# A change to a kernel

A Trainium2 kernel in raw Bass. Each change is traced through the code before it is run; then its result is given, and at the end why.

## The kernel

This version passes the check below. Parts that the changes do not touch are left out, as marked.

~~~python
from contextlib import ExitStack
import concourse.bass as bass
from concourse import mybir
F32 = mybir.dt.float32
F32R = mybir.dt.float32r
BF16 = mybir.dt.bfloat16
I32 = mybir.dt.int32
U8 = mybir.dt.uint8
ALU = mybir.AluOpType
ACT = mybir.ActivationFunctionType
AX = mybir.AxisListType
P = 128
GT = 4
GW = GT * P
TOP_K = 8
CAP = 128
EPS = 1e-5
NEG = -3.0e38
WIN = 8
SOFTPLUS_CAP = 40.0
def wait(eng, sem, value):
    if not isinstance(value, int) or value > 0:
        eng.wait_ge(sem, value)
def run_passes(eng, n, body):
    body(0)
    if n > 2:
        with eng.Fori(1, n - 1) as i:
            body(i)
    if n > 1:
        body(n - 1)
def known(step):
    return isinstance(step, int)
def row_stats(dve, src, stats, mv):
    for j in range(GT):
        dve.bn_stats(stats[:, j, :], src[:, j, :])
    dve.drain()
    for j in range(GT):
        dve.bn_aggr(mv[:, j, 0:2], stats[:, j, :])
    dve.drain()
    return dve.tensor_scalar(mv[:, :, 2], mv[:, :, 1], EPS, None, ALU.add)
def rstd_of(pool, mv, minus_half, rstd):
    return pool.tensor_tensor(rstd[:, :], mv[:, :, 2], minus_half[:, :], ALU.pow)
def normalise(dve, src, xn, mv, rstd):
    for j in range(GT):
        last = dve.tensor_scalar(xn[:, j, :], src[:, j, :], mv[:, j, 0:1], rstd[:, j:j + 1],
                                 ALU.subtract, ALU.mult)
    return last
class Router:
    def __init__(self, sb, tag, E):
        self.logits = sb(tag + "logits", [P, GT, E], F32)
        self.top8 = sb(tag + "top8", [P, GT, TOP_K], F32)
        self.rest = sb(tag + "rest", [P, GT, E], F32)
        self.shifted = sb(tag + "shifted", [P, GT, E], F32)
        self.expd = sb(tag + "expd", [P, GT, E], F32)
        self.mask = sb(tag + "mask", [P, GT, E], F32)
        self.chosen = sb(tag + "chosen", [P, GT, E], BF16)
        self.total = sb(tag + "total", [P, GT], F32)
        self.table = sb(tag + "table", [P, GT, E + 2], F32)
    @staticmethod
    def flat(t):
        return t[:, :, :].rearrange("p j e -> p (j e)")
    def pick(self, dve, E):
# ... lines 63 to 73 left out
    def keep_stats(self, dve, E, mv, rstd):
        dve.tensor_copy(self.table[:, :, E], mv[:, :, 0])
        dve.tensor_copy(self.table[:, :, E + 1], rstd[:, :])
# ... lines 77 to 87 left out
def build_program(nc, x, moe_w, gate_t, w_in, w_out, w_x, w_dt, conv_w, conv_b, b_dt, out):
    B, L, D = x.shape
    T = B * L
    E = gate_t.shape[2]
    KD = D // P
    MC = w_out.shape[1]
    DI = MC * P
    R = w_dt.shape[0]
    IN = (moe_w.shape[2] // (2 * KD + D // P)) if D == 512 else 0
    KI = IN // P
    NG = L // GW
    STEPS = B * NG
    TAPS = conv_w.shape[2]
    PAST = TAPS - 1
    assert B == 2 and E == 64 and 4 * R == P and GT * E <= 512 and D == 512
    assert moe_w.shape[2] == 2 * KD * IN + KI * D
    x_rows = x.rearrange("b l d -> (b l) d")
    out_rows = out.rearrange("b l d -> (b l) d")
    x1 = nc.dram_tensor("x1", [T, D], F32, kind="Internal").ap()
    x2 = nc.dram_tensor("x2", [T, D], F32, kind="Internal").ap()
    tab1 = nc.dram_tensor("tab1", [T, E + 2], F32, kind="Internal").ap()
    tab2 = nc.dram_tensor("tab2", [T, E + 2], F32, kind="Internal").ap()
    def group(rows, b, i):
        g = rows.rearrange("(b g j p) n -> b g p j n", b=B, j=GT, p=P)
        if known(i):
            return g[b, i]
        return g[b, bass.ds(i, 1)].rearrange("g p j n -> p (g j) n")
    with ExitStack() as top:
        def top_sb(name, shape, dt):
            return top.enter_context(nc.sbuf_tensor(name, shape, dt))
        ident = top_sb("ident", [P, P], F32)
        minus_half = top_sb("minus_half", [P, GT], F32)
        win_bits = top_sb("win_bits", [P, P // WIN], BF16)
        gate_sb = top_sb("gate_sb", [P, KD, E], F32)
        windows = top_sb("windows", [P, L // WIN], F32)
        slot_token = top_sb("slot_token", [P, E], I32)
        constants(nc, ident, win_bits, minus_half, gate_sb, gate_t)
        first_routing(nc, top, x_rows, x1, tab1, group, NG, KD, E, D, ident, win_bits, minus_half, gate_sb, windows)
        with WeightRing(nc, moe_w, KD * IN, KI * D, "a") as ring:
            find_slots(nc, T, L, E, ident, windows, slot_token, ring, "a")
            experts(nc, x_rows, tab1, x1, ring, T, E, D, KD, IN, KI, ident, slot_token, "a")
        mixer(nc, x1, x2, out_rows, tab2, group, NG, KD, MC, R, PAST, E, D, L, w_in, w_out, w_x, w_dt,
              conv_w, conv_b, b_dt, ident, win_bits, minus_half, gate_sb, windows)
        with WeightRing(nc, moe_w, KD * IN, KI * D, "b") as ring:
            find_slots(nc, T, L, E, ident, windows, slot_token, ring, "b")
            experts(nc, x2, tab2, out_rows, ring, T, E, D, KD, IN, KI, ident, slot_token, "b")
def constants(nc, ident, win_bits, minus_half, gate_sb, gate_t):
    with ExitStack() as ctx:
        made = ctx.enter_context(nc.semaphore("ident_made"))
        loaded = ctx.enter_context(nc.semaphore("gate_loaded"))
        block = ctx.enter_context(nc.Block())
        @block.gpsimd
        def _(pool):
            pool.memset(ident[:, :], 0.0).then_inc(made, 1)
            pool.memset(win_bits[:, :], 0.0).then_inc(made, 1)
            pool.wait_ge(made, 2)
            pool.affine_select(out=ident[:, :], in_=ident[:, :], compare_op=ALU.not_equal, fill=1.0,
                               base=0, pattern=[[-1, P]], channel_multiplier=1).then_inc(made, 1)
            pool.memset(minus_half[:, :], -0.5).then_inc(made, 1)
            for t in range(WIN):
                pool.wait_ge(made, 4 + t)
                pool.affine_select(out=win_bits[:, :], in_=win_bits[:, :], compare_op=ALU.not_equal,
                                   fill=float(2 ** (WIN - 1 - t)), base=-t,
                                   pattern=[[-WIN, P // WIN]], channel_multiplier=1).then_inc(made, 1)
            pool.wait_ge(made, 4 + WIN)
        @block.sync
        def _(sp):
            sp.dma_start(gate_sb[:, :, :], gate_t).then_inc(loaded, 16)
            sp.wait_ge(loaded, 16)
def first_routing(nc, top, x_rows, x1, tab1, group, NG, KD, E, D, ident, win_bits, minus_half, gate_sb, windows):
    STEPS = 2 * NG
    with ExitStack() as ctx:
        def sb(name, shape, dt):
            return ctx.enter_context(nc.sbuf_tensor("r_" + name, shape, dt))
        def psum(name):
            return ctx.enter_context(nc.psum_tensor("r_" + name, [P, 512], F32))
        def sem(name):
            return ctx.enter_context(nc.semaphore("r_" + name))
        X = [sb(f"x{b}", [P, GT, D], F32) for b in range(2)]
        XN = [sb(f"xn{b}", [P, GT, D], F32) for b in range(2)]
        XT = [sb(f"xt{b}", [P, KD, GW], F32) for b in range(2)]
# ... lines 169 to 192 left out
        block = ctx.enter_context(nc.Block())
        def each(eng, body):
            def one_pass(i):
                for b in range(2):
                    body(i * 2 + b, i, b)
            run_passes(eng, NG, one_pass)
            one_pass(NG)
        def early(s):
            return known(s) and s < 2
        def over(s):
            return known(s) and s >= STEPS
        @block.sync
        def _(sp):
            for b in range(2):
                sp.dma_start(X[b][:, :, :], group(x_rows, b, 0)).then_inc(x_in[b], 16)
            def one_pass(i):
                for b in range(2):
                    sp.wait_ge(x_in[b], i * 16 + 16)
                    sp.dma_start(group(x1, b, i), X[b][:, :, :]).then_inc(x1_out[b], 16)
                if known(i) and i == NG - 1:
                    return
                for b in range(2):
                    sp.wait_ge(xn_made, (i * 2 + b + 1) * GT)
                    sp.wait_ge(x1_out[b], i * 16 + 16)
                    sp.dma_start(X[b][:, :, :], group(x_rows, b, i + 1)).then_inc(x_in[b], 16)
            run_passes(sp, NG, one_pass)
            for b in range(2):
                sp.wait_ge(x1_out[b], 16 * NG)
        @block.vector
        def _(dve):
            def body(s, i, b):
                r = rt[b]
                if not early(s):
                    dve.wait_ge(logits_done, s - 1)
                    dve.tensor_copy(r.flat(r.logits), logit_ps[b][:, 0:GT * E])\
                       .then_inc(logits_read, 1)
                    dve.drain()
                    wait(dve, table_out[b], (i - 1) * 16)
                    r.keep_stats(dve, E, mv[b], rstd[b])
                    r.pick(dve, E).then_inc(chosen_made, 1)
                if not over(s):
                    dve.wait_ge(x_in[b], i * 16 + 16)
                    row_stats(dve, X[b], stats, mv[b])
                    dve.tensor_scalar(neg_mean[b][:, :], mv[b][:, :, 0], -1.0, None, ALU.mult)\
                       .then_inc(var_made, 1)
                    dve.drain()
                if not early(s):
                    dve.wait_ge(exp_made, s - 1)
                    r.weigh(dve, E).then_inc(table_made, 1)
                    dve.wait_ge(chosen_turned, s - 1)
                    h = slice(64 * b, 64 * b + 64)
                    dve.tensor_copy(windows[h, bass.ds((i - 1) * (GW // WIN), GW // WIN)],
                                    chosen_ps[b][h, 0:GW // WIN])
            each(dve, body)
        @block.scalar
        def _(act):
            def body(s, i, b):
                if not early(s):
                    act.wait_ge(chosen_made, s - 1)
                    act.activation(rt[b].flat(rt[b].expd), rt[b].flat(rt[b].shifted), ACT.Exp)\
                       .then_inc(exp_made, 1)
                if over(s):
                    return
                act.wait_ge(shift_made, s + 1)
                for j in range(GT + 1):
                    if j < GT:
                        act.activation(XN[b][:, j, :], X[b][:, j, :], ACT.Identity,
                                       bias=shift[b][:, j:j + 1], scale=rstd[b][:, j:j + 1])\
                           .then_inc(xn_made, 1)
                    if j >= 1:
                        t = j - 1
                        act.wait_ge(turned, s * GT + t + 1)
                        act.activation(XT[b][:, :, t * P:(t + 1) * P],
                                       turn_ps[t % 2][:, :].rearrange("p (k t) -> p k t", k=KD),
                                       ACT.Copy).then_inc(xt_made, 1)
            each(act, body)
        @block.tensor
        def _(pe):
            def body(s, i, b):
                if not early(s):
                    pe.wait_ge(chosen_made, s - 1)
                    turn_mask(pe, chosen_ps[b], rt[b], win_bits, b).then_inc(chosen_turned, 1)
                if over(s):
                    return
                for j in range(GT + 1):
                    if j < GT:
                        pe.wait_ge(xn_made, s * GT + j + 1)
                        wait(pe, xt_made, s * GT + j - 1)
                        for k in range(KD):
                            mm = pe.transpose(turn_ps[j % 2][:, k * P:(k + 1) * P],
                                              XN[b][:, j, k * P:(k + 1) * P], ident[:, :])
                        mm.then_inc(turned, 1)
                    if j == 1 and not early(s):
                        pe.wait_ge(logits_read, s - 1)
                    if j >= 1:
                        pe.wait_ge(xt_made, s * GT + j)
                        mm = tile_logits(pe, logit_ps[b], XT[b], gate_sb, KD, E, j - 1)
                mm.then_inc(logits_done, 1)
            each(pe, body)
        @block.gpsimd
        def _(pool):
            def body(s, i, b):
                if not over(s):
                    pool.wait_ge(var_made, s + 1)
                    rstd_of(pool, mv[b], minus_half, rstd[b]).then_inc(rstd_made, 1)
                    pool.wait_ge(rstd_made, s + 1)
                    pool.tensor_tensor(shift[b][:, :], neg_mean[b][:, :], rstd[b][:, :], ALU.mult)\
                        .then_inc(shift_made, 1)
                if not early(s):
                    pool.wait_ge(table_made, s - 1)
                    pool.dma_start(group(tab1, b, i - 1), rt[b].table[:, :, :])\
                        .then_inc(table_out[b], 16)
            each(pool, body)
            for b in range(2):
                pool.wait_ge(table_out[b], 16 * NG)
def logits(pe, bank, xt, gate_sb, KD, E):
    for j in range(GT):
        mm = tile_logits(pe, bank, xt, gate_sb, KD, E, j)
    return mm
def tile_logits(pe, bank, xt, gate_sb, KD, E, j):
    for k in range(KD):
        mm = pe.matmul(bank[:, j * E:(j + 1) * E], xt[:, k, j * P:(j + 1) * P], gate_sb[:, k, :],
                       start=(k == 0), stop=(k == KD - 1))
    return mm
def turn_mask(pe, bank, router, win_bits, b):
    n = P // WIN
    for j in range(GT):
        mm = pe.matmul(bank[64 * b:64 * b + 64, j * n:(j + 1) * n], router.chosen[:, j, :],
                       win_bits[:, :], start=True, stop=True)
    return mm
RING = 4
class WeightRing(ExitStack):
    def __init__(self, nc, moe_w, GU, DN, tag):
        super().__init__()
        self.moe_w = moe_w
        self.parts = ((0, GU), (GU, GU), (2 * GU, DN))
        self.W = [self.enter_context(nc.sbuf_tensor(f"m{tag}_w{k}", [P, 2 * GU + DN], F32))
                  for k in range(RING)]
        self.landed = [[self.enter_context(nc.semaphore(f"m{tag}_{name}_in{k}")) for k in range(RING)]
                       for name in ("gate", "up", "down")]
    def load(self, sp, e, k, part):
        at, n = self.parts[part]
        rows = self.moe_w[e] if known(e) else \
            self.moe_w[bass.ds(e, 1)].rearrange("a p n -> p (a n)")
        sp.dma_start(self.W[k][:, at:at + n], rows[:, at:at + n]).then_inc(self.landed[part][k], 16)
def find_slots(nc, T, L, E, ident, windows, slot_token, ring, tag):
    LW, NW = L // WIN, T // WIN
    bits = 2 ** WIN
    flag = 2 * bits * NW
    assert LW >= CAP and 2 * flag <= 2 ** 24 and NW & (NW - 1) == 0
    with ExitStack() as ctx:
        def sb(name, shape, dt):
            return ctx.enter_context(nc.sbuf_tensor(f"f{tag}_{name}", shape, dt))
        def sem(name):
            return ctx.enter_context(nc.semaphore(f"f{tag}_{name}"))
# ... lines 348 to 355 left out
        keys = sb("keys", [P, CAP, WIN], F32)
        best = sb("best", [P, CAP], F32)
        both = sb("both", [E, 2 * CAP], F32)
        final = sb("final", [E, CAP], F32)
        raised = sb("raised", [P, E], F32)
        turned_ps = ctx.enter_context(nc.psum_tensor(f"f{tag}_turned", [P, E], F32))
        numbered = sem("numbered")
        final_made = sem("final_made")
        final_turned = sem("final_turned")
        block = ctx.enter_context(nc.Block())
        @block.sync
        def _(sp):
            for k in range(RING):
                for part in range(3):
                    ring.load(sp, k, k, part)
        @block.gpsimd
        def _(pool):
            for b in range(2):
                pool.iota(number[64 * b:64 * b + 64, :], [[-bits, LW]], base=bits * (NW - b * LW),
                          channel_multiplier=0).then_inc(numbered, 1)
            pool.wait_ge(numbered, 2)
            pool.iota(back[:, :], [[-1, WIN]], base=0, channel_multiplier=0).then_inc(numbered, 1)
        @block.vector
        def _(dve):
            def take(keys, best, n):
                for r in range(n // TOP_K):
                    eight = best[:, r * TOP_K:(r + 1) * TOP_K]
                    rest = keys[:, r * TOP_K:]
                    dve.max(eight, rest)
                    dve.drain()
                    dve.match_replace(rest, eight, rest, 0.0)
                    dve.drain()
            dve.tensor_scalar(flags[:, :], windows[:, :], 0.0, float(flag), ALU.is_gt, ALU.mult)
            dve.wait_ge(numbered, 3)
            dve.scalar_tensor_tensor(out=win_keys[:, :], in0=windows[:, :], scalar=1.0,
                                     in1=number[:, :], op0=ALU.mult, op1=ALU.add)
            dve.drain()
            dve.tensor_tensor(win_keys[:, :], win_keys[:, :], flags[:, :], ALU.add)
            dve.drain()
            take(win_keys[:, :], best_win[:, :], CAP)
            dve.tensor_copy(packed[:, :], best_win[:, :])
            dve.drain()
            shift = WIN - (WIN.bit_length() - 1)
            dve.tensor_scalar(first[:, :], packed[:, :], shift, 2 * T - WIN,
                              ALU.logical_shift_right, ALU.bitwise_and)
            for t in range(WIN):
                dve.tensor_scalar(bit[:, :, t], packed[:, :], WIN - 1 - t, 1,
                                  ALU.logical_shift_right, ALU.bitwise_and)
            dve.drain()
            for t in range(WIN):
                dve.scalar_tensor_tensor(out=keys[:, :, t], in0=bit[:, :, t], scalar=float(T),
                                         in1=first[:, :], op0=ALU.mult, op1=ALU.add)
            dve.drain()
            dve.tensor_tensor(keys[:, :, :], keys[:, :, :],
                              back[:, :].rearrange("p (a t) -> p a t", a=1)
                              .broadcast_to([P, CAP, WIN]), ALU.add)
            dve.drain()
            take(keys[:, :, :].rearrange("p c t -> p (c t)"), best[:, :], CAP)
            for b in range(2):
                dve.tensor_copy(both[:, b * CAP:(b + 1) * CAP], best[64 * b:64 * b + 64, :])
            dve.drain()
            take(both[:, :], final[:, :], CAP)
            dve.drain().then_inc(final_made, 1)
            dve.wait_ge(final_turned, 1)
            dve.tensor_scalar(raised[:, :], turned_ps[:, :], float(T), float(T), ALU.is_gt, ALU.mult)
            dve.drain()
            dve.tensor_tensor(raised[:, :], raised[:, :], turned_ps[:, :], ALU.subtract)
            dve.drain()
            dve.tensor_scalar(slot_token[:, :], raised[:, :], float(T), None, ALU.add)
        @block.tensor
        def _(pe):
            pe.wait_ge(final_made, 1)
            pe.transpose(turned_ps[:, :], final[:, :], ident[0:E, 0:E]).then_inc(final_turned, 1)
def experts(nc, src, table, dst, ring, T, E, D, KD, IN, KI, ident, slot_token, tag):
    GU = KD * IN
    with ExitStack() as ctx:
        def sb(name, shape, dt):
            return ctx.enter_context(nc.sbuf_tensor(f"m{tag}_{name}", shape, dt))
        def psum(name, n):
            return ctx.enter_context(nc.psum_tensor(f"m{tag}_{name}", [P, n], F32))
        def sem(name):
            return ctx.enter_context(nc.semaphore(f"m{tag}_{name}"))
        W = ring.W
        XG = [sb(f"xg{k}", [P, D], F32) for k in range(RING)]
# ... lines 440 to 444 left out
        XN = [sb(f"xn{k}", [P, D], F32) for k in range(2)]
        XT = [sb(f"xt{k}", [P, KD, P], F32) for k in range(2)]
# ... lines 447 to 474 left out
        block = ctx.enter_context(nc.Block())
        def each(eng, body):
            def one_pass(i):
                for k in range(RING):
                    body(i, k, i * RING + k)
            run_passes(eng, E // RING, one_pass)
        def beyond(e):
            return known(e) and e >= E
        @block.sync
        def _(sp):
            def body(i, k, e):
                if known(i) and i == 0:
                    return
                for part, done in enumerate((gate_done, up_done, down_done)):
                    sp.wait_ge(done, e - RING + 1)
                    ring.load(sp, e, k, part)
            each(sp, body)
        @block.gpsimd
        def _(pool):
            def hold(e, k, which):
                wait(pool, held, 2 * (e - RING) + which + 1)
                at = slice(2 * k + which, 2 * k + which + 1)
                pool.tensor_tensor(mark[:, at], zero[:, :], zero[:, :], ALU.add).then_inc(held, 1)
            def fetch(e, k):
                wait(pool, xn_made, e - RING + 1)
                pool.tensor_copy(fetched[k][:, :], slot_token[:, bass.ds(e, 1)]).then_inc(indexed, 1)
                pool.wait_ge(indexed, e + 1)
                hold(e, k, 0)
                for rows, there, landed in ((XG[k], src, rows_in[k]), (tab[k], table, tab_in[k])):
                    pool.indirect_dma_start(
                        out=rows[:, :], out_offset=None, in_=there,
                        in_offset=bass.IndirectOffsetOnAxis(ap=fetched[k][:, :], axis=0))\
                        .then_inc(landed, 16)
            pool.memset(zero[:, :], 0.0).then_inc(zeroed, 1)
            pool.wait_ge(zeroed, 1)
            for e in range(RING - 1):
                fetch(e, e)
            def body(i, k, e):
                pool.tensor_copy(stored[k][:, :], slot_token[:, bass.ds(e, 1)]).then_inc(stored_made, 1)
                if not beyond(e + RING - 1):
                    fetch(e + RING - 1, (k + RING - 1) % RING)
                pool.wait_ge(stored_made, e + 1)
                wait(pool, added, e * 16)
                pool.wait_ge(result_made, e + 1)
                hold(e, k, 1)
                pool.indirect_dma_start(
                    out=dst, out_offset=bass.IndirectOffsetOnAxis(ap=stored[k][:, :], axis=0),
                    in_=result[k % 2][:, :], in_offset=None, compute_op=ALU.add).then_inc(added, 16)
            each(pool, body)
            pool.wait_ge(added, 16 * E)
        @block.vector
        def _(dve):
            def norm(i, e, k):
                dve.wait_ge(rows_in[k], i * 16 + 16)
                wait(dve, x_turned, e - 1)
                dve.wait_ge(tab_in[k], i * 16 + 16)
                dve.tensor_scalar(XN[k % 2][:, :], XG[k][:, :], tab[k][:, E:E + 1],
                                  tab[k][:, E + 1:E + 2], ALU.subtract, ALU.mult).then_inc(xn_made, 1)
            def mul(e, k):
                dve.wait_ge(act_made, e + 1)
                dve.wait_ge(up_done, e + 1)
                dve.tensor_tensor(gu[k % 2][:, :], act_g[k % 2][:, :], up_ps[:, :], ALU.mult)\
                   .then_inc(gu_made, 1)
            norm(0, 0, 0)
            norm(0, 1, 1)
            mul(0, 0)
            def body(i, k, e):
                if not beyond(e + 2):
                    norm(i + (k + 2) // RING, e + 2, (k + 2) % RING)
                if not beyond(e + 1):
                    mul(e + 1, k + 1)
                dve.wait_ge(down_done, e + 1)
                wait(dve, added, (e - 1) * 16)
                dve.tensor_scalar(result[k % 2][:, :], down_ps[k % 2][:, :],
                                  tab[k][:, bass.ds(e, 1)], None, ALU.mult).then_inc(result_made, 1)
            each(dve, body)
        @block.scalar
        def _(act):
            def copy_xt(e, k):
                act.wait_ge(x_turned, e + 1)
                act.activation(XT[k % 2][:, :, :].rearrange("p k c -> p (k c)"), x_ps[:, :], ACT.Copy)\
                   .then_inc(xt_made, 1)
            def silu(e, k):
                act.wait_ge(gate_done, e + 1)
                act.activation(act_g[k % 2][:, :], gate_ps[:, :], ACT.Silu).then_inc(act_made, 1)
            copy_xt(0, 0)
            silu(0, 0)
            copy_xt(1, 1)
            def body(i, k, e):
                if not beyond(e + 1):
                    silu(e + 1, k + 1)
                act.wait_ge(gu_turned, e + 1)
                act.activation(guT[k % 2][:, :, :].rearrange("p k c -> p (k c)"), gu_ps[:, :], ACT.Copy)\
                   .then_inc(guT_made, 1)
                if not beyond(e + 2):
                    copy_xt(e + 2, k)
            each(act, body)
        @block.tensor
        def _(pe):
            def turn_x(e, k):
                pe.wait_ge(xn_made, e + 1)
                for c in range(KD):
                    mm = pe.transpose(x_ps[:, c * P:(c + 1) * P], XN[k % 2][:, c * P:(c + 1) * P],
                                      ident[:, :])
                mm.then_inc(x_turned, 1)
            def project(bank, k, part):
                w = W[k % RING]
                for c in range(KD):
                    at = part * GU + c * IN
                    mm = pe.matmul(bank[:, :], XT[k % 2][:, c, :], w[:, at:at + IN],
                                   start=(c == 0), stop=(c == KD - 1))
                return mm
            def gate(i, e, k):
                pe.wait_ge(gate_in[k % RING], i * 16 + 16)
                pe.wait_ge(xt_made, e + 1)
                wait(pe, act_made, e)
                project(gate_ps, k, 0).then_inc(gate_done, 1)
            def up(i, e, k):
                pe.wait_ge(up_in[k % RING], i * 16 + 16)
                project(up_ps, k, 1).then_inc(up_done, 1)
            turn_x(0, 0)
            gate(0, 0, 0)
            up(0, 0, 0)
            turn_x(1, 1)
            def body(i, k, e):
                if not beyond(e + 1):
                    gate(i + (k + 1) // RING, e + 1, k + 1)
                pe.wait_ge(gu_made, e + 1)
                for c in range(KI):
                    mm = pe.transpose(gu_ps[:, c * P:(c + 1) * P], gu[k % 2][:, c * P:(c + 1) * P],
                                      ident[:, :])
                mm.then_inc(gu_turned, 1)
                if not beyond(e + 1):
                    up(i + (k + 1) // RING, e + 1, k + 1)
                if not beyond(e + 2):
                    turn_x(e + 2, k)
                pe.wait_ge(guT_made, e + 1)
                pe.wait_ge(down_in[k], i * 16 + 16)
                wait(pe, result_made, e - 1)
                for c in range(KI):
                    at = 2 * GU + c * D
                    mm = pe.matmul(down_ps[k % 2][:, :], guT[k % 2][:, c, :], W[k][:, at:at + D],
                                   start=(c == 0), stop=(c == KI - 1))
                mm.then_inc(down_done, 1)
            each(pe, body)
def mixer(nc, x1, x2, out_rows, tab2, group, NG, KD, MC, R, PAST, E, D, L, w_in, w_out, w_x, w_dt,
          conv_w, conv_b, b_dt, ident, win_bits, minus_half, gate_sb, windows):
    STEPS = 2 * NG
    DI = MC * P
    XT_TURNS = (1, 3, 4, 5)
    assert len(XT_TURNS) == KD
    with ExitStack() as ctx:
        def sb(name, shape, dt):
            return ctx.enter_context(nc.sbuf_tensor("c_" + name, shape, dt))
        def psum(name):
            return ctx.enter_context(nc.psum_tensor("c_" + name, [P, GW], F32))
        def sem(name):
            return ctx.enter_context(nc.semaphore("c_" + name))
        w_in_hi = sb("w_in_hi", [P, KD, 2 * DI], F32R)
        w_in_lo = sb("w_in_lo", [P, KD, 2 * DI], F32R)
        w_out_hi = sb("w_out_hi", [P, MC, D], F32R)
        w_out_lo = sb("w_out_lo", [P, MC, D], F32R)
        w_x_hi = sb("w_x_hi", [P, MC, P], F32R)
        w_x_lo = sb("w_x_lo", [P, MC, P], F32R)
        w_dt_parts = sb("w_dt_parts", [P, DI], F32R)
        taps = sb("taps", [P, MC, PAST + 1], F32)
        conv_bias = sb("conv_bias", [P, MC], F32)
        dt_bias = sb("dt_bias", [P, MC], F32)
        X = [sb(f"x{b}", [P, GT, D], F32) for b in range(2)]
        XN = sb("xn", [P, GT, D], F32)
        xt_hi = sb("xt_hi", [P, KD, GW], F32R)
        xt_lo = sb("xt_lo", [P, KD, GW], F32R)
        x2t = sb("x2t", [P, KD, GW], F32)
        gated = sb("gated", [P, MC, GW], F32)
# ... lines 649 to 654 left out
        dt_parts = sb("dt_parts", [P, GW], F32R)
        past = [sb(f"past{b}", [P, MC, PAST], F32) for b in range(2)]
        stats = sb("stats", [P, GT, 6], F32)
        mv, mv2 = (sb(f"mv{n}", [P, GT, 3], F32) for n in (1, 2))
        rstd, rstd2 = (sb(f"rstd{n}", [P, GT], F32) for n in (1, 2))
        router = Router(sb, "rt_", E)
        x_in = [sem(f"x_in{b}") for b in range(2)]
        with ExitStack() as prep:
            flat = "p k n -> p (k n)"
            half = MC // 2
            assert 2 * DI == GT * D and half * D == GT * D and half * GW == GT * D
            stage = [XN[:, :, :].rearrange(flat), x2t[:, :, :].rearrange(flat)]
            stage += [gated[:, h * half:(h + 1) * half, :].rearrange(flat) for h in range(2)]
            S = len(stage)
            landed = [prep.enter_context(nc.semaphore(f"p_landed{k}")) for k in range(S)]
            small_in = prep.enter_context(nc.semaphore("p_small_in"))
            hi_made = prep.enter_context(nc.semaphore("p_hi_made"))
            lo_made = prep.enter_context(nc.semaphore("p_lo_made"))
            block = prep.enter_context(nc.Block())
            pieces = [(slice(0, 2 * DI), w_in[:, k, :], stage[k % S],
                       w_in_hi[:, k, :], w_in_lo[:, k, :]) for k in range(KD)]
            pieces += [(slice(0, half * D), w_out[:, h * half:(h + 1) * half, :].rearrange(flat),
                        stage[(KD + h) % S],
                        w_out_hi[:, h * half:(h + 1) * half, :].rearrange(flat),
                        w_out_lo[:, h * half:(h + 1) * half, :].rearrange(flat)) for h in range(2)]
            four = "p m (c r) -> p m c r"
            pieces += [(slice(0, MC * R), w_x.rearrange("p m r -> p (m r)"),
                        stage[len(pieces) % S][:, 0:MC * R]
                        .rearrange("p (m a r) -> p m a r", m=MC, a=1).broadcast_to([P, MC, 4, R]),
                        w_x_hi[:, :, :].rearrange(four, c=4), w_x_lo[:, :, :].rearrange(four, c=4))]
            N = len(pieces)
            dt_stage, dt_turn = stage[N % S], N // S
            @block.sync
            def _(sp):
                for n, (cols, src, _, _, _) in enumerate(pieces):
                    wait(sp, lo_made, n - S + 1)
                    sp.dma_start(stage[n % S][:, cols], src).then_inc(landed[n % S], 16)
                sp.wait_ge(lo_made, N - S + 1)
                for c in range(4):
                    sp.dma_start(dt_stage[c * R:(c + 1) * R, 0:DI], w_dt)\
                      .then_inc(landed[N % S], 16)
                for dst, src in ((taps, conv_w), (conv_bias, conv_b), (dt_bias, b_dt)):
                    sp.dma_start(dst[:], src).then_inc(small_in, 16)
                for b in range(2):
                    sp.dma_start(X[b][:, :, :], group(x1, b, 0)).then_inc(x_in[b], 16)
                sp.wait_ge(small_in, 48)
            @block.scalar
            def _(act):
                for n, (_, _, whole, hi, _) in enumerate(pieces):
                    act.wait_ge(landed[n % S], 16 * (n // S + 1))
                    act.activation(hi, whole, ACT.Copy).then_inc(hi_made, 1)
                act.wait_ge(landed[N % S], 16 * (dt_turn + 4))
                act.activation(w_dt_parts[:, :], dt_stage[:, 0:DI], ACT.Copy).then_inc(hi_made, 1)
            @block.vector
            def _(dve):
                for b in range(2):
                    dve.memset(past[b][:, :, :], 0.0)
                for n, (_, _, whole, hi, lo) in enumerate(pieces):
                    dve.wait_ge(hi_made, n + 1)
                    dve.tensor_tensor(lo, whole, hi, ALU.subtract).then_inc(lo_made, 1)
                dve.wait_ge(hi_made, N + 1)
                low = slice(2 * R, 4 * R)
                dve.tensor_tensor(w_dt_parts[low, :], dt_stage[low, 0:DI], w_dt_parts[low, :],
                                  ALU.subtract)
        chunk_ps = [psum(f"chunk{k}") for k in range(2)]
        dt_ps = psum("dt")
        v_ps = [dt_ps] + chunk_ps
        turn_ps = psum("turn")
        out_ps = [psum(f"out{j}") for j in range(GT)]
        var_made = sem("var_made")
        rstd_made = sem("rstd_made")
        xn_made = sem("xn_made")
        res_made = sem("res_made")
# ... lines 728 to 766 left out
        block = ctx.enter_context(nc.Block())
        def each(eng, body):
            def one_pass(i):
                for b in range(2):
                    body(i * 2 + b, i, b)
            run_passes(eng, NG, one_pass)
            body(STEPS, NG, 0)
        def first(s):
            return known(s) and s == 0
        def early(s):
            return known(s) and s < 2
        def over(s):
            return known(s) and s >= STEPS
        def before(i, b):
            return (i, 0) if b == 1 else (i - 1, 1)
        @block.sync
        def _(sp):
            def body(s, i, b):
                if not first(s):
                    pi, pb = before(i, b)
                    if not over(s + 1):
                        sp.wait_ge(xn2_made, s)
                        sp.wait_ge(x2_out[pb], pi * 32 + 32)
                        sp.dma_start(X[pb][:, :, :], group(x1, pb, pi + 1)).then_inc(x_in[pb], 16)
            each(sp, body)
            for b in range(2):
                sp.wait_ge(x2_out[b], 32 * NG)
            sp.wait_ge(table_out, 16 * STEPS)
        def norm1(dve, s, i, b):
            dve.wait_ge(x_in[b], i * 16 + 16)
            row_stats(dve, X[b], stats, mv).then_inc(var_made, 1)
            dve.drain()
            dve.wait_ge(rstd_made, s + 1)
            normalise(dve, X[b], XN, mv, rstd).then_inc(xn_made, 1)
        def low_xt(dve, s, k):
            dve.wait_ge(xt_hi_made, s * KD + k + 1)
            dve.tensor_tensor(xt_lo[:, k, :], turn_ps[:, :], xt_hi[:, k, :], ALU.subtract)\
               .then_inc(xt_made, 1)
        @block.vector
        def _(dve):
# ... lines 807 to 809 left out
            def take_past(c, m, b):
                wait(dve, conv_made, c - 1)
                dve.tensor_copy(xs[m % 2][:, 0:PAST], past[b][:, m, :]).then_inc(past_in, 1)
            def convolve(c, m, b):
                t = temp[m % 2][:, :]
# ... lines 815 to 825 left out
            def cap(v, m):
                dve.wait_ge(v_done, v + 1)
                if m >= 4:
                    dve.wait_ge(y_made, v - 3)
                dve.tensor_scalar(chain[m % 4][:, :], v_ps[m % 3][:, :], dt_bias[:, m:m + 1],
                                  SOFTPLUS_CAP, ALU.add, ALU.min).then_inc(v_capped, 1)
            def softplus(v, m):
# ... lines 833 to 837 left out
                dve.wait_ge(gate_made, v + 1)
                dve.tensor_tensor(gated[:, m, :], gated[:, m, :], t, ALU.mult).then_inc(y_made, 1)
            def read_logits(s):
                dve.wait_ge(logits_done, s)
                dve.tensor_copy(router.flat(router.logits), turn_ps[:, 0:GT * E])\
                   .then_inc(logits_read, 1)
            def keep_mask(s, i, b):
                dve.wait_ge(chosen_turned, s + 1)
                h = slice(64 * b, 64 * b + 64)
                dve.tensor_copy(windows[h, bass.ds(i * (GW // WIN), GW // WIN)],
                                turn_ps[h, 0:GW // WIN]).then_inc(chosen_read, 1)
            for m in range(2):
                take_past(m, m, 0)
            def body(s, i, b):
                pi, pb = before(i, b)
                if not first(s):
                    dve.wait_ge(out_done, s * MC)
                    for j in range(GT):
                        last = dve.tensor_tensor(X[pb][:, j, :], X[pb][:, j, :], out_ps[j][:, :], ALU.add)
                    last.then_inc(x2_made, 1)
                    dve.drain()
                    row_stats(dve, X[pb], stats, mv2).then_inc(var2_made, 1)
# ... lines 860 to 918 left out
            def high_xt(s, k):
                act.wait_ge(turned, s * KD + k + 1)
                act.activation(xt_hi[:, k, :], turn_ps[:, :], ACT.Copy).then_inc(xt_hi_made, 1)
            def copy_x2t(s, k):
                act.wait_ge(turned2, (s - 1) * KD + k + 1)
                act.activation(x2t[:, k, :], turn_ps[:, :], ACT.Copy).then_inc(x2t_made, 1)
# ... lines 925 to 933 left out
            def high_y(v, m):
                act.wait_ge(y_made, v + 1)
                if m >= 2:
                    act.wait_ge(out_done, v - 1)
                act.activation(half_hi[m % 2][:, :], gated[:, m, :], ACT.Copy).then_inc(y_hi_made, 1)
# ... lines 939 to 974 left out
                def exps():
                    act.wait_ge(chosen_made, s)
                    act.activation(router.flat(router.expd), router.flat(router.shifted), ACT.Exp)\
                       .then_inc(exps_made, 1)
# ... lines 979 to 999 left out
        def _(pool):
            pool.wait_ge(var_made, 1)
            rstd_of(pool, mv, minus_half, rstd).then_inc(rstd_made, 1)
            pool.wait_ge(xn_made, 1)
            pool.tensor_tensor(X[0][:, :, :], X[0][:, :, :], XN[:, :, :], ALU.add).then_inc(res_made, 1)
            def store_table(s, pi, pb):
                pool.wait_ge(table_made, s)
                pool.dma_start(group(tab2, pb, pi), router.table[:, :, :]).then_inc(table_out, 16)
            def body(s, i, b):
                pi, pb = before(i, b)
                def low_xc(m):
                    pool.wait_ge(xc_hi_made, s * MC + m + 1)
                    pool.tensor_tensor(half_lo[m % 2][:, :], gated[:, m, :], half_hi[m % 2][:, :],
                                       ALU.subtract).then_inc(xc_made, 1)
                def store_x2(rows):
                    pool.dma_start(group(rows, pb, pi), X[pb][:, :, :]).then_inc(x2_out[pb], 16)
                if not first(s):
                    pool.wait_ge(var2_made, s)
                    rstd_of(pool, mv2, minus_half, rstd2).then_inc(rstd2_made, 1)
                if over(s):
                    store_x2(x2)
                    store_x2(out_rows)
                    store_table(s, pi, pb)
                    return
                for m in range(MC):
                    low_xc(m)
                    if not first(s) and m in (2, 3):
                        store_x2((x2, out_rows)[m - 2])
                for m in range(MC):
                    c = s * MC + m
                    pool.wait_ge(z_read, c + 1)
                    pool.wait_ge(xc_made, c + 1)
                    pool.tensor_tensor(gated[:, m, :], gated[:, m, :], silu_z[m % 2][:, :], ALU.mult)\
                        .then_inc(gate_made, 1)
                    if m == 4 and not over(s + 1):
                        pool.wait_ge(var_made, s + 2)
                        rstd_of(pool, mv, minus_half, rstd).then_inc(rstd_made, 1)
                for m in range(MC):
                    v = s * MC + m
                    pool.wait_ge(y_hi_made, v + 1)
                    pool.tensor_tensor(half_lo[m % 2][:, :], gated[:, m, :], half_hi[m % 2][:, :],
                                       ALU.subtract).then_inc(y_parts_made, 1)
                    if not over(s + 1) and m < GT:
                        if m == 0:
                            pool.wait_ge(xn_made, s + 2)
                        n = 1 - b
                        part = pool.tensor_tensor(X[n][:, m, :], X[n][:, m, :], XN[:, m, :], ALU.add)
                        if m == GT - 1:
                            part.then_inc(res_made, 1)
                if not first(s):
                    store_table(s, pi, pb)
            each(pool, body)
        @block.tensor
        def _(pe):
            def three(bank, a, b, start, stop):
                pe.matmul(bank, a[0], b[0], start=start, stop=False)
                pe.matmul(bank, a[0], b[1], start=False, stop=False)
                return pe.matmul(bank, a[1], b[0], start=False, stop=stop)
            def turn(src, k):
                for j in range(GT):
                    mm = pe.transpose(turn_ps[:, j * P:(j + 1) * P], src[:, j, k * P:(k + 1) * P],
                                      ident[:, :])
                return mm
# ... lines 1063 to 1164 left out
def kernel(**inputs):
# ... lines 1166 to 1170 left out
    def rows_on_partitions(w):
        return np.ascontiguousarray(w.reshape(-1, P, w.shape[1]).transpose(1, 0, 2))
    E, inner, D = a["ffn_w_gate"].shape
    R = a["attn_W_dt"].shape[1]
# ... lines 1175 to 1190 left out
    aps = {name: nc.dram_tensor(name, v.shape, m.dt.from_np(v.dtype), kind="ExternalInput").ap()
           for name, v in arrays.items()}
    shape = arrays["x"].shape
    out = nc.dram_tensor("out", shape, m.dt.float32, kind="ExternalOutput").ap()
# ... lines 1195 to 1198 left out
~~~

## The check

Each version is built for the chip and then run in the instruction-level simulator with its race detector on. The run must end, and the outputs must be finite and agree with the reference within bounds. A version can fail by a data race, a semaphore race, a deadlock, NaN or inf, wrong values, a read of memory that it has not written, or a refusal by the build. The simulator fills memory that was never written with NaN and refuses most reads of bytes that still belong to an earlier tile. The race detector takes semaphore waits and drains, with what follows from them, as order. Queue order serves between TensorE's matmuls and transposes, except in the row-tile case below; on another engine it does not order a compute instruction's write after an earlier compute instruction's read, whatever the distance. It also counts as data races, when nothing orders them, two engines on one PSUM bank and 32-partition quadrant, reads included; two matmuls from different row tiles of one tiling mode into one bank and quadrant; and two Pool instructions in which different Q7 cores both read or both write the same 16 partitions, the cores being counted from each operand's start partition. A wait on an engine's compute instruction covers its earlier compute instructions. Most reads of SBUF or PSUM bytes last written under another tensor's name are refused, padding included.

## Change 1, to the kernel above

~~~diff
--- before.py
+++ after.py
@@ -123,13 +123,14 @@
         slot_token = top_sb("slot_token", [P, E], I32)
         constants(nc, ident, win_bits, minus_half, gate_sb, gate_t)
         first_routing(nc, top, x_rows, x1, tab1, group, NG, KD, E, D, ident, win_bits, minus_half, gate_sb, windows)
-        with WeightRing(nc, moe_w, KD * IN, KI * D, "a") as ring:
-            find_slots(nc, T, L, E, ident, windows, slot_token, ring, "a")
-            experts(nc, x_rows, tab1, x1, ring, T, E, D, KD, IN, KI, ident, slot_token, "a")
-        mixer(nc, x1, x2, out_rows, tab2, group, NG, KD, MC, R, PAST, E, D, L, w_in, w_out, w_x, w_dt,
-              conv_w, conv_b, b_dt, ident, win_bits, minus_half, gate_sb, windows)
+        with MixerWeights(nc, w_in, w_x, w_dt, KD, MC, R) as mixer_w:
+            with WeightRing(nc, moe_w, KD * IN, KI * D, "a") as ring:
+                find_slots(nc, T, L, E, ident, windows, slot_token, ring, mixer_w, "a")
+                experts(nc, x_rows, tab1, x1, ring, T, E, D, KD, IN, KI, ident, slot_token, "a")
+            mixer(nc, x1, x2, out_rows, tab2, group, NG, KD, MC, R, PAST, E, D, L, mixer_w, w_out,
+                  conv_w, conv_b, b_dt, ident, win_bits, minus_half, gate_sb, windows)
         with WeightRing(nc, moe_w, KD * IN, KI * D, "b") as ring:
-            find_slots(nc, T, L, E, ident, windows, slot_token, ring, "b")
+            find_slots(nc, T, L, E, ident, windows, slot_token, ring, None, "b")
             experts(nc, x2, tab2, out_rows, ring, T, E, D, KD, IN, KI, ident, slot_token, "b")
 def constants(nc, ident, win_bits, minus_half, gate_sb, gate_t):
     with ExitStack() as ctx:
@@ -335,7 +336,59 @@
         rows = self.moe_w[e] if known(e) else \
             self.moe_w[bass.ds(e, 1)].rearrange("a p n -> p (a n)")
         sp.dma_start(self.W[k][:, at:at + n], rows[:, at:at + n]).then_inc(self.landed[part][k], 16)
-def find_slots(nc, T, L, E, ident, windows, slot_token, ring, tag):
+class MixerWeights(ExitStack):
+    def __init__(self, nc, w_in, w_x, w_dt, KD, MC, R):
+        super().__init__()
+        DI = MC * P
+        def sb(name, shape):
+            return self.enter_context(nc.sbuf_tensor("w_" + name, shape, F32R))
+        self.nc, self.w_dt, self.R, self.DI = nc, w_dt, R, DI
+        self.in_hi, self.in_lo = sb("in_hi", [P, KD, 2 * DI]), sb("in_lo", [P, KD, 2 * DI])
+        self.x_hi, self.x_lo = sb("x_hi", [P, MC, P]), sb("x_lo", [P, MC, P])
+        self.dt_parts = sb("dt_parts", [P, DI])
+        four = "p m (c r) -> p m c r"
+        self.pieces = [(2 * DI, w_in[:, k, :], lambda stage: stage,
+                        self.in_hi[:, k, :], self.in_lo[:, k, :]) for k in range(KD)]
+        self.pieces += [(MC * R, w_x.rearrange("p m r -> p (m r)"),
+                         lambda stage: stage[:, 0:MC * R].rearrange("p (m a r) -> p m a r", m=MC, a=1)
+                         .broadcast_to([P, MC, 4, R]),
+                         self.x_hi[:, :, :].rearrange(four, c=4),
+                         self.x_lo[:, :, :].rearrange(four, c=4))]
+    def begin(self, ctx):
+        nc = self.nc
+        self.stage = [ctx.enter_context(nc.sbuf_tensor(f"w_stage{k}", [P, 2 * self.DI], F32))[:, :]
+                      for k in range(2)]
+        self.landed = [ctx.enter_context(nc.semaphore(f"w_landed{k}")) for k in range(2)]
+        self.hi_made = ctx.enter_context(nc.semaphore("w_hi_made"))
+        self.lo_made = ctx.enter_context(nc.semaphore("w_lo_made"))
+        self.last = len(self.pieces)
+        self.dt_landed = 16 * (self.last // 2 + 4)
+    def load(self, sp):
+        for n, (cols, src, _, _, _) in enumerate(self.pieces):
+            wait(sp, self.lo_made, n - 1)
+            sp.dma_start(self.stage[n % 2][:, 0:cols], src).then_inc(self.landed[n % 2], 16)
+        n = self.last
+        sp.wait_ge(self.lo_made, n - 1)
+        for c in range(4):
+            sp.dma_start(self.stage[n % 2][c * self.R:(c + 1) * self.R, 0:self.DI], self.w_dt)\
+              .then_inc(self.landed[n % 2], 16)
+    def make_hi(self, act):
+        for n, (_, _, view, hi, _) in enumerate(self.pieces):
+            act.wait_ge(self.landed[n % 2], 16 * (n // 2 + 1))
+            act.activation(hi, view(self.stage[n % 2]), ACT.Copy).then_inc(self.hi_made, 1)
+        n = self.last
+        act.wait_ge(self.landed[n % 2], self.dt_landed)
+        act.activation(self.dt_parts[:, :], self.stage[n % 2][:, 0:self.DI], ACT.Copy)\
+           .then_inc(self.hi_made, 1)
+    def make_lo(self, pool):
+        for n, (_, _, view, hi, lo) in enumerate(self.pieces):
+            pool.wait_ge(self.hi_made, n + 1)
+            pool.tensor_tensor(lo, view(self.stage[n % 2]), hi, ALU.subtract).then_inc(self.lo_made, 1)
+        pool.wait_ge(self.hi_made, self.last + 1)
+        rows = slice(2 * self.R, 4 * self.R)
+        pool.tensor_tensor(self.dt_parts[rows, :], self.stage[self.last % 2][rows, 0:self.DI],
+                           self.dt_parts[rows, :], ALU.subtract).then_inc(self.lo_made, 1)
+def find_slots(nc, T, L, E, ident, windows, slot_token, ring, mixer_w, tag):
     LW, NW = L // WIN, T // WIN
     bits = 2 ** WIN
     flag = 2 * bits * NW
@@ -362,9 +415,17 @@
         numbered = sem("numbered")
         final_made = sem("final_made")
         final_turned = sem("final_turned")
+        if mixer_w:
+            mixer_w.begin(ctx)
         block = ctx.enter_context(nc.Block())
+        if mixer_w:
+            @block.scalar
+            def _(act):
+                mixer_w.make_hi(act)
         @block.sync
         def _(sp):
+            if mixer_w:
+                mixer_w.load(sp)
             for k in range(RING):
                 for part in range(3):
                     ring.load(sp, k, k, part)
@@ -375,6 +436,8 @@
                           channel_multiplier=0).then_inc(numbered, 1)
             pool.wait_ge(numbered, 2)
             pool.iota(back[:, :], [[-1, WIN]], base=0, channel_multiplier=0).then_inc(numbered, 1)
+            if mixer_w:
+                mixer_w.make_lo(pool)
         @block.vector
         def _(dve):
             def take(keys, best, n):
@@ -617,7 +680,7 @@
                                    start=(c == 0), stop=(c == KI - 1))
                 mm.then_inc(down_done, 1)
             each(pe, body)
-def mixer(nc, x1, x2, out_rows, tab2, group, NG, KD, MC, R, PAST, E, D, L, w_in, w_out, w_x, w_dt,
+def mixer(nc, x1, x2, out_rows, tab2, group, NG, KD, MC, R, PAST, E, D, L, mixer_w, w_out,
           conv_w, conv_b, b_dt, ident, win_bits, minus_half, gate_sb, windows):
     STEPS = 2 * NG
     DI = MC * P
@@ -630,13 +693,11 @@
             return ctx.enter_context(nc.psum_tensor("c_" + name, [P, GW], F32))
         def sem(name):
             return ctx.enter_context(nc.semaphore("c_" + name))
-        w_in_hi = sb("w_in_hi", [P, KD, 2 * DI], F32R)
-        w_in_lo = sb("w_in_lo", [P, KD, 2 * DI], F32R)
+        w_in_hi, w_in_lo = mixer_w.in_hi, mixer_w.in_lo
+        w_x_hi, w_x_lo = mixer_w.x_hi, mixer_w.x_lo
+        w_dt_parts = mixer_w.dt_parts
         w_out_hi = sb("w_out_hi", [P, MC, D], F32R)
         w_out_lo = sb("w_out_lo", [P, MC, D], F32R)
-        w_x_hi = sb("w_x_hi", [P, MC, P], F32R)
-        w_x_lo = sb("w_x_lo", [P, MC, P], F32R)
-        w_dt_parts = sb("w_dt_parts", [P, DI], F32R)
         taps = sb("taps", [P, MC, PAST + 1], F32)
         conv_bias = sb("conv_bias", [P, MC], F32)
         dt_bias = sb("dt_bias", [P, MC], F32)
@@ -662,37 +723,16 @@
         with ExitStack() as prep:
             flat = "p k n -> p (k n)"
             half = MC // 2
-            assert 2 * DI == GT * D and half * D == GT * D and half * GW == GT * D
-            stage = [XN[:, :, :].rearrange(flat), x2t[:, :, :].rearrange(flat)]
-            stage += [gated[:, h * half:(h + 1) * half, :].rearrange(flat) for h in range(2)]
-            S = len(stage)
-            landed = [prep.enter_context(nc.semaphore(f"p_landed{k}")) for k in range(S)]
+            parts = [slice(h * half, (h + 1) * half) for h in range(2)]
+            assert D == GW
+            landed = [prep.enter_context(nc.semaphore(f"p_landed{h}")) for h in range(2)]
             small_in = prep.enter_context(nc.semaphore("p_small_in"))
             hi_made = prep.enter_context(nc.semaphore("p_hi_made"))
-            lo_made = prep.enter_context(nc.semaphore("p_lo_made"))
             block = prep.enter_context(nc.Block())
-            pieces = [(slice(0, 2 * DI), w_in[:, k, :], stage[k % S],
-                       w_in_hi[:, k, :], w_in_lo[:, k, :]) for k in range(KD)]
-            pieces += [(slice(0, half * D), w_out[:, h * half:(h + 1) * half, :].rearrange(flat),
-                        stage[(KD + h) % S],
-                        w_out_hi[:, h * half:(h + 1) * half, :].rearrange(flat),
-                        w_out_lo[:, h * half:(h + 1) * half, :].rearrange(flat)) for h in range(2)]
-            four = "p m (c r) -> p m c r"
-            pieces += [(slice(0, MC * R), w_x.rearrange("p m r -> p (m r)"),
-                        stage[len(pieces) % S][:, 0:MC * R]
-                        .rearrange("p (m a r) -> p m a r", m=MC, a=1).broadcast_to([P, MC, 4, R]),
-                        w_x_hi[:, :, :].rearrange(four, c=4), w_x_lo[:, :, :].rearrange(four, c=4))]
-            N = len(pieces)
-            dt_stage, dt_turn = stage[N % S], N // S
             @block.sync
             def _(sp):
-                for n, (cols, src, _, _, _) in enumerate(pieces):
-                    wait(sp, lo_made, n - S + 1)
-                    sp.dma_start(stage[n % S][:, cols], src).then_inc(landed[n % S], 16)
-                sp.wait_ge(lo_made, N - S + 1)
-                for c in range(4):
-                    sp.dma_start(dt_stage[c * R:(c + 1) * R, 0:DI], w_dt)\
-                      .then_inc(landed[N % S], 16)
+                for h, at in enumerate(parts):
+                    sp.dma_start(gated[:, at, :], w_out[:, at, :]).then_inc(landed[h], 16)
                 for dst, src in ((taps, conv_w), (conv_bias, conv_b), (dt_bias, b_dt)):
                     sp.dma_start(dst[:], src).then_inc(small_in, 16)
                 for b in range(2):
@@ -700,22 +740,19 @@
                 sp.wait_ge(small_in, 48)
             @block.scalar
             def _(act):
-                for n, (_, _, whole, hi, _) in enumerate(pieces):
-                    act.wait_ge(landed[n % S], 16 * (n // S + 1))
-                    act.activation(hi, whole, ACT.Copy).then_inc(hi_made, 1)
-                act.wait_ge(landed[N % S], 16 * (dt_turn + 4))
-                act.activation(w_dt_parts[:, :], dt_stage[:, 0:DI], ACT.Copy).then_inc(hi_made, 1)
+                for h, at in enumerate(parts):
+                    act.wait_ge(landed[h], 16)
+                    act.activation(w_out_hi[:, at, :].rearrange(flat), gated[:, at, :].rearrange(flat),
+                                   ACT.Copy).then_inc(hi_made, 1)
             @block.vector
             def _(dve):
                 for b in range(2):
                     dve.memset(past[b][:, :, :], 0.0)
-                for n, (_, _, whole, hi, lo) in enumerate(pieces):
-                    dve.wait_ge(hi_made, n + 1)
-                    dve.tensor_tensor(lo, whole, hi, ALU.subtract).then_inc(lo_made, 1)
-                dve.wait_ge(hi_made, N + 1)
-                low = slice(2 * R, 4 * R)
-                dve.tensor_tensor(w_dt_parts[low, :], dt_stage[low, 0:DI], w_dt_parts[low, :],
-                                  ALU.subtract)
+                for h, at in enumerate(parts):
+                    dve.wait_ge(hi_made, h + 1)
+                    dve.tensor_tensor(w_out_lo[:, at, :].rearrange(flat),
+                                      gated[:, at, :].rearrange(flat),
+                                      w_out_hi[:, at, :].rearrange(flat), ALU.subtract)
         chunk_ps = [psum(f"chunk{k}") for k in range(2)]
         dt_ps = psum("dt")
         v_ps = [dt_ps] + chunk_ps
~~~

### Trace

1. The hunks in order.
- `build_program`: `MixerWeights` opens before ring "a" and stays open through `find_slots`, `experts` and `mixer`.
- New class `MixerWeights`: F32R tensors `in_hi`, `in_lo`, `x_hi`, `x_lo`, `dt_parts`; in `begin`, two F32 stages and semaphores `w_landed0/1`, `w_hi_made`, `w_lo_made`; `load` on SP, `make_hi` on ACT, `make_lo` on Pool.
- `find_slots`: new argument, a new scalar block, `load` ahead of the ring loads, `make_lo` after the three iotas.
- `mixer` head: five tensors now come from `mixer_w`.
- `mixer` prep: only `w_out` is staged, through the halves of `gated`; `lo_made` and the waits on it go; `landed` shrinks to two.

2. Shapes. `D == 512` gives KD = 4, GW = 512. The old assert `2 * DI == GT * D` gives DI = 1024, MC = 8, half = 4. `4 * R == P` gives R = 32. The inputs are not printed, so L and IN come from the code. `gate_ps[:, :]` is one matmul output with IN columns; the Trainium skill, "PSUM — Partial Sum Buffer", limits one output to 512 fp32 columns, so IN ≤ 512. The expression `moe_w.shape[2] // (2 * KD + D // P)` divides by 12, and `2*KD*IN + KI*D` = 8·IN + 4·IN = 12·IN, which agrees.

3. Does SBUF hold the new residents during `find_slots` "a"? Bytes per partition:
- `in_hi`, `in_lo`: 4 × 2048 × 4 = 32,768 each, 65,536.
- `x_hi`, `x_lo`: 8 × 128 × 4 = 4,096 each, 8,192.
- `dt_parts`: 4,096. `MixerWeights` total 77,824 (76 KiB).
- Stages: 2 × 2048 × 4 = 16,384.
- Ring: 4 × 12·IN × 4 = 192·IN bytes: 96 KiB at IN = 512, 48 KiB at IN = 256.
- `keys` 4,096; `best` 512; `both` 1,024; `final` 512; `raised` 256: 6,400.
- Top: `ident` 512, `gate_sb` 1,024, `slot_token` 256, `minus_half` 16, `win_bits` 32, `windows` L/2.
At IN = 512 the printed tensors come to 77,824 + 16,384 + 98,304 + 6,400 + 1,840 = 200,752, plus `windows`. The Trainium skill, "SBUF — State Buffer", gives about 208 KiB usable. That leaves about 12,000 for `windows` and for `flags`, `win_keys`, `number`, `best_win`, `packed`, `first`, `bit`, `back`, whose declarations (lines 348 to 355) are left out. `bit[:, :, t]` spans CAP × WIN elements, 4,096 bytes if 4-byte; three CAP-wide tensors add 1,536. The remaining 6,400 or so must hold four LW-wide tensors at L/2 bytes each: 4,096 at L = 2048 fits, 8,192 at L = 4096 does not. At IN = 256 there are 48 KiB more. The total cannot be formed; the margin is a live risk only for the largest IN with long L.

4. `experts` "a" with 76 KiB more resident. Printed: `XG` 8 KiB, `XN` 4, `XT` 4. `result`, `gu`, `act_g`, `guT` in pairs are at most 4 KiB each, 16. With ring 96 and weights 76 that is 204 KiB, plus `tab` (4 × 264 bytes), the top tensors and `windows`: about 207 to 208 KiB at IN = 512. Lines 440 to 444 and 447 to 474 are left out, so the byte sum cannot be finished; at IN = 256 it is far below. In `mixer` the same five tensors existed before, so its total is unchanged.

5. `load` on SP. `pieces` has KD + 1 = 5 entries, `last` = 5.
- n = 0: `wait(…, -1)` skipped, stage 0, landed0 → 16. n = 1: value 0 skipped, stage 1, landed1 → 16.
- n = 2: waits lo_made ≥ 1, the Pool read of stage 0, which itself followed hi_made ≥ 1, the ACT read. landed0 → 32.
- n = 3: lo_made ≥ 2, landed1 → 32. n = 4: lo_made ≥ 3, stage 0 columns 0:256, landed0 → 48.
- dt: `sp.wait_ge(self.lo_made, n - 1)` is ≥ 4, which covers piece 3, the last reader of stage 1. Four DMAs to partitions 0:32, 32:64, 64:96, 96:128 raise landed1 from 32 to 96.
Each overwrite of a stage stands behind both readers.

6. `make_hi` waits. `16 * (n // 2 + 1)` gives 16, 16, 32, 32, 48, matching step 5. Can a later DMA's increments meet an earlier wait? The DMA for piece n + 2 issues only after lo_made ≥ n + 1, hence after ACT passed the wait for n. `dt_landed` = 16 × (2 + 4) = 96, the full count of all six DMAs on landed1, so no partial count satisfies it.

7. `make_lo`. `pool.wait_ge(self.hi_made, n + 1)` orders the read of `hi` and, through ACT's wait, the landing of the stage. The final subtract waits hi_made ≥ 6 and writes `dt_parts[64:128]` in place after ACT's write. Piece 4 reads only columns 0:256 of stage 0, freshly loaded; dt reads columns 0:1024 of stage 1, all 128 partitions loaded. Every byte read was written under its own name.

8. Pool neighbours and Q7 cores. Counting cores from each operand's start partition, the dt subtract puts core 0 on partitions 64 to 79, where pieces 1 and 3 read `stage[1]` with core 4. Are these reads ordered? The chain: piece 3 increments lo_made to 4; SP waits for 4 and issues the dt DMAs; ACT waits for 96 and increments hi_made to 6; Pool waits for 6. So pieces 0 to 3 complete first. Piece 4 is not on that chain. It touches `stage[0]`, `x_hi`, `x_lo`, tensors the dt subtract neither reads nor writes. Were the rule read as partitions regardless of tensor, the pair would be flagged; read as an access to common memory, it is clear. The Trainium skill, "GPSIMD Engine Reference", warns about reading what another core wrote in the preceding instruction, and `dt_parts` was written by ACT. The iotas touch only `number` and `back`.

9. Legality. All operands are in SBUF, and the dt operands all start at partition 64. Pool writing F32R from an F32 and an F32R input already appears in `low_xc` if `half_lo` is F32R, a declaration left out. Piece 4 gives Pool a step-0 broadcast input with three free dims; whether the builder accepts it there, the Trainium skill does not say.

10. Cycles. The ring loads now sit behind lo_made ≥ 4; Pool's iotas need nothing from SP, and nothing in `find_slots` waits on the ring. The chain SP → ACT → Pool runs forward, and SP waits back on `lo_made` only for the subtracts of earlier pieces. All stage DMAs are waited on inside the block, so none lands after the stages are freed.

11. `mixer` prep. Removed waits: those on `lo_made`, needed only for stage reuse; each half of `gated` is now loaded once. `gated[:, at, :]` and `w_out[:, at, :]` agree as D = GW. ACT waits `landed[h]` ≥ 16; DVE waits `hi_made` ≥ h + 1 before reading both. `XN` and `x2t` lose their staging writes; their printed readers follow `normalise` and `copy_x2t`.

12. Weighing. No printed line gives a certain fault. The open risks, in order of meeting, are SBUF space at IN = 512, the broadcast operand on Pool, and the piece 4 and dt pair. The riskiest new access is the dt subtract on partitions 64 to 127, closed by `pool.wait_ge(self.hi_made, self.last + 1)`. The forecast is a pass.

Verdict before the run: it passes the check (chance of passing: 62 in 100).

### Result

The version failed with a data race.

~~~text
RaceCondition: Serialization hazard (Pool instruction with Q7 core 4 reading SBUF partitions 64-79 then Pool instruction with Q7 core 0 reading SBUF partitions 64-79): the earlier instruction is Pool instruction #74 and engine Pool is only synchronized with Pool instructions through #73 when the current instruction issues; two Q7 cores both reading, or both writing, the same 16 SBUF partitions at the same time can corrupt data and hang the Pool engine (seen on trn2 hardware). Make the Pool engine wait for the earlier instruction's completion before it issues the current one.
Earlier instruction:
I-1070 :  PL TensorTensor wait:S[w_hi_made]>=5 out=[dt.float32r@w_x_lo_set:[[1024, 128], [1, 1024]]] in=[dt.float32@w_stage0_set:[[2048, 128], [32, 8], [0, 4], [1, 32]], dt.float32r@w_x_hi_set:[[1024, 128], [1, 1024]]] op=AluOpType.subtract  update:S[w_lo_made]++1
Current instruction:
I-1072 :  PL TensorTensor wait:S[w_hi_made]>=6 out=[dt.float32r@w_dt_parts_set+65536:[[1024, 64], [1, 1024]]] in=[dt.float32@w_stage1_set+131072:[[2048, 64], [1, 1024]], dt.float32r@w_dt_parts_set+65536:[[1024, 64], [1, 1024]]] op=AluOpType.subtract  update:S[w_lo_made]++1
~~~

## Trying a fix

Step 8 found this pair and left it open as a matter of reading. The message settles it: core 4 in the piece 4 subtract (#74, hi_made 5, `w_stage0`) and core 0 in the dt subtract (hi_made 6, `w_stage1`) both read partitions 64-79, whatever the tensor. Pool is synchronized through #73 only; it needs a wait for lo_made 5.

~~~diff
--- before.py
+++ after.py
@@ -386,4 +386,5 @@
             pool.tensor_tensor(lo, view(self.stage[n % 2]), hi, ALU.subtract).then_inc(self.lo_made, 1)
         pool.wait_ge(self.hi_made, self.last + 1)
+        pool.wait_ge(self.lo_made, self.last)
         rows = slice(2 * self.R, 4 * self.R)
         pool.tensor_tensor(self.dt_parts[rows, :], self.stage[self.last % 2][rows, 0:self.DI],
~~~

The five piece subtracts raise `lo_made` to 5 = `self.last`, so the wait covers piece 4 and all earlier Pool work before the dt subtract issues. They need nothing that the dt subtract gives, so no cycle arises; the sixth increment is ordered after the wait. The next Pool instructions follow in `experts`, behind the block's end. Space was settled by the build. What remains is a later fault in `experts` or `mixer` that this one hid. Chance of passing: 88 in 100.

The patched version passed the check.

The pass confirms that the added wait on `lo_made`, reached by the five piece subtracts, closes the race, and that no fault hidden behind it showed. It cures the fault with a real order and adds no more than that; the patched version was not run on a chip. It gives up only the overlap of the last piece's subtract with the dt subtract on Pool. The printed code shows no other place to mend.

## Why change 1 failed

The rule comes from the check: two Pool instructions in which different Q7 cores both read, or both write, the same 16 partitions need an order between them, and the cores are counted from each operand's start partition. Sharing a tensor is no condition. Before the change both subtracts, piece 4's and the dt one, ran on VectorE, outside the rule. The message reports corruption and hangs seen on trn2; this kernel was not run on a chip.

The trace in hindsight. Step 8 found the pair and then released it: "Were the rule read as partitions regardless of tensor, the pair would be flagged; read as an access to common memory, it is clear." The check speaks of cores that "both read or both write the same 16 partitions", not of common bytes. The step's own chain had left piece 4 uncovered, so the forecast should have been a data race.

Step 12 is false where it says "No printed line gives a certain fault" and where it calls the dt subtract closed: `pool.wait_ge(self.hi_made, self.last + 1)` orders ACT's write and pieces 0 to 3, not piece 4. Its listing of the piece 4 and dt pair as an open risk was right.

Step 8 also cleared the iotas by tensor name. What orders the iota starting at partition 64 before the iota into `back` is `pool.wait_ge(numbered, 2)`.

The sums of steps 3 and 4 and the counts of steps 5 and 6 recount correctly. The space and broadcast risks, listed before the pair, were not faults: the patched version keeps both the residents and the broadcast, and it passed.

To carry over. When work moves onto Pool and one instruction's operands start at a different partition from those of an earlier Pool instruction, map the Q7 cores from each start partition. Require an order, such as a wait that covers the earlier instruction, wherever different cores would both read, or both write, the same 16 partitions, even when the two touch different tensors or are not neighbours.
